# A change to a kernel

A Trainium2 kernel in raw Bass. Each change is traced through the code before it is run; then its result is given, and at the end why.

## The inputs

From the reference program:

~~~python
kernel_name = 'mk_gnn_preln_d4_gnn_r32_1f10a5'
~~~

The reference program's inputs, by name, type and shape:

~~~text
x: float32 [3125, 32]
src: int32 [53125]
dst: int32 [53125]
edge_attr_16: float32 [53125, 16]
edge_type_20: int32 [53125]
L0_gnn_V1: float32 [8, 32, 32]
L0_gnn_a1: float32 [20, 8]
L0_gnn_loop1: float32 [32, 32]
L0_gnn_b1: float32 [32]
L0_gnn_V2: float32 [8, 32, 32]
L0_gnn_a2: float32 [20, 8]
L0_gnn_loop2: float32 [32, 32]
L0_gnn_b2: float32 [32]
L2_gnn_W1f: float32 [80, 64]
L2_gnn_b1f: float32 [64]
L2_gnn_W2f: float32 [64, 32]
L2_gnn_b2f: float32 [32]
L2_gnn_W1b: float32 [80, 64]
L2_gnn_b1b: float32 [64]
L2_gnn_W2b: float32 [64, 32]
L2_gnn_b2b: float32 [32]
L2_gnn_W1n: float32 [64, 64]
L2_gnn_b1n: float32 [64]
L2_gnn_W2n: float32 [64, 32]
L2_gnn_b2n: float32 [32]
L3_gnn_Wq: float32 [32, 32]
L3_gnn_Wk: float32 [32, 32]
L3_gnn_Wv: float32 [32, 32]
L3_gnn_Wo: float32 [32, 32]
~~~

## The kernel

This version passes the check below. Parts that the changes do not touch are left out, as marked.

~~~python
from contextlib import ExitStack
import concourse.bass as bass
from concourse import mybir
ALU = mybir.AluOpType
ACT = mybir.ActivationFunctionType
F32 = mybir.dt.float32
BF16 = mybir.dt.bfloat16
F16 = mybir.dt.float16
I32 = mybir.dt.int32
U32 = mybir.dt.uint32
AX_X = mybir.AxisListType.X
P = 128
# ... lines 13 to 19 left out
HEADS, DH = 4, 8
# ... lines 21 to 26 left out
G = 8
# ... lines 28 to 36 left out
OW = F + HEADS
BANK = 512
# ... lines 39 to 67 left out
def build(nc, a, out):
# ... lines 69 to 88 left out
    with ctx:
# ... lines 90 to 96 left out
        s = {
            "ident": sb(ctx, "ident", [P, P]),
            "identb": sb(ctx, "identb", [P, P], BF16),
# ... lines 100 to 133 left out
def sort_edges(nc, a, s, d, sb, ps, sem):
    with ExitStack() as st:
# ... lines 136 to 142 left out
        with ExitStack() as st2:
# ... lines 144 to 159 left out
            pcnt = ps(st2, "p_counts", [P, BANK])
            pcol = ps(st2, "p_column", [P, BANK])
            pdb = ps(st2, "p_block_of_tile", [P, BANK])
# ... lines 163 to 170 left out
            with nc.Block() as block:
# ... lines 172 to 185 left out
                def _(pool):
                    pool.memset(s["ident"][:], 0.0).then_inc(consts, 1)
                    pool.memset(s["identb"][:], 0.0).then_inc(consts, 1)
# ... lines 189 to 197 left out
                    for m in (s["ident"], s["identb"]):
# ... lines 199 to 265 left out
                def _(pe):
# ... lines 267 to 269 left out
                    pe.matmul(pcnt[:, NB:2 * NB], below[0:EP, :], cnt[:], start=False, stop=True,
                              skip_group_check=True).then_inc(counts_ready, 1)
# ... lines 272 to 408 left out
def table_stage(nc, a, s, d, sb, ps, sem, st, layer, W, w_ready):
    half = R * F // 2
    y = [sb(st, f"message_rows{layer}{i}", [P, R * F]) for i in range(2)]
    pt = [ps(st, f"p_turn{layer}{i}", [P, BANK]) for i in range(2)]
    py = [[ps(st, f"p_message{layer}{i}{j}", [P, BANK]) for j in range(2)] for i in range(2)]
# ... lines 414 to 467 left out
def add_up_pass(nc, s, sb, ps, sem, name, table, index, init, finish):
    with ExitStack() as st:
# ... lines 470 to 472 left out
        acc = ps(st, f"{name}_acc", [P, 2 * BANK])
# ... lines 474 to 476 left out
        with nc.Block() as block:
# ... lines 478 to 502 left out
            def _(pe):
# ... lines 504 to 506 left out
                with pe.Fori(0, ROUNDS) as i:
                    for b in range(BUFS):
# ... lines 509 to 512 left out
                        for t in range(G):
                            col = pe.snap(regs[t], min_val=0, max_val=(NB - 1) * F)
                            last = pe.matmul(acc[:, bass.ds(col, F)], hot[b][:, t, :], rows[b][:, t, :],
                                             start=False, stop=True, skip_group_check=True)
# ... lines 517 to 520 left out
def clear_acc(pe, s, zeros, banks):
    for bank in banks:
        pe.matmul(bank, s["ones"][0:1, :], zeros[0:1, :], start=True, stop=True, skip_group_check=True)
def relational_layers(nc, a, s, d, sb, ps, sem):
    def layer(k, after, load=None, **more):
        with ExitStack() as st0:
            loop = sb(st0, f"w_loop{k}", [F + 1, F])
            loop_in = sem(st0, f"loop_in{k}")
            def init(st, acc):
# ... lines 530 to 535 left out
                def pe_part(pe):
                    pe.wait_ge(loop_in, 32)
                    for b in range(NB):
                        pe.matmul(acc[:, b * F:(b + 1) * F], s["hT"][:, b * P:(b + 1) * P], loop[:],
                                  start=(b * F % BANK == 0), stop=True, skip_group_check=True)
# ... lines 541 to 580 left out
def sum_layer(nc, a, s, d, sb, ps, sem, more):
    G, PT, bufs = 11, 3, 4
# ... lines 583 to 587 left out
    with ExitStack() as st:
        zeros = sb(st, "sum_zeros", [1, BANK])
# ... lines 590 to 595 left out
        with ExitStack() as st2:
            pt = ps(st2, "p_sum_source", [P, BANK])
# ... lines 598 to 629 left out
        with ExitStack() as st2:
# ... lines 631 to 637 left out
            acc = ps(st2, "sum_acc", [P, 2 * BANK])
            pp = [ps(st2, f"p_sum_picked{b}", [P, BANK]) for b in range(2)]
# ... lines 640 to 644 left out
            with nc.Block() as block:
# ... lines 646 to 696 left out
                def _(pe):
# ... lines 698 to 700 left out
                    clear_acc(pe, s, zeros, [acc[:, 0:BANK], acc[:, BANK:2 * BANK]])
                    regs = [pe.alloc_register(f"sum_col{t}") for t in range(G)]
                    with pe.Fori(0, rounds) as i:
                        for b in range(bufs):
# ... lines 705 to 715 left out
                            for t in range(GT):
                                col = pe.snap(regs[t], min_val=0, max_val=(NB - 1) * F)
                                pe.matmul(acc[:, bass.ds(col, F)], hot[b][:, t, :], rows[b][:, t, :],
                                          start=False, stop=True, skip_group_check=True)
                            pe.wait_ge(pick_taken, g + 1)
                            for t in range(PT):
                                col = pe.snap(regs[GT + t], min_val=0, max_val=(NB - 1) * F)
                                for k in range(3):
                                    last = pe.matmul(acc[:, bass.ds(col, F)], hotb[b][:, t, :],
                                                     picked[b % 2][:, (3 * t + k) * F:(3 * t + k + 1) * F],
                                                     start=False, stop=True, skip_group_check=True)
# ... lines 727 to 731 left out
def flow_front(nc, a, s, sb, sem, st):
    f = {
# ... lines 734 to 740 left out
        "zeros": sb(st, "flow_zeros", [1, BANK]),
# ... lines 742 to 790 left out
def flow_layer(nc, a, s, d, sb, ps, sem, front):
    G = 4
    rounds = T // G // BUFS
    stage = stages(rounds)
    with ExitStack() as st:
# ... lines 796 to 798 left out
        accF = ps(st, "flow_acc_fwd", [P, 2 * BANK])
        accB = ps(st, "flow_acc_bwd", [P, 2 * BANK])
        with ExitStack() as st2:
# ... lines 802 to 811 left out
            pOT = ps(st2, "p_onehot_turned", [P, 2 * BANK], BF16)
            pXT = ps(st2, "p_x_turned", [P, BANK])
            pH = ps(st2, "p_hidden", [P, BANK])
            pQ = ps(st2, "p_dst_rows", [P, BANK])
# ... lines 816 to 822 left out
            with nc.Block() as block:
# ... lines 824 to 876 left out
                def _(act):
# ... lines 878 to 886 left out
                    def destinations(i, g, b):
                        act.wait_ge(q_done, g + 1)
                        act.copy(X[b][:, :, F:2 * F], pQ[:, 0:G * F].rearrange("p (t f) -> p t f", f=F))\
# ... lines 890 to 901 left out
                def _(pe):
# ... lines 903 to 905 left out
                    def turn_onehots(i, g, b):
                        pe.wait_ge(hot_ready, g + 1)
                        for t in range(G):
                            last = pe.transpose(pOT[:, t * P:(t + 1) * P], hot[b][:, t, :], s["identb"][:])
                        last.then_inc(ot_done, 1)
                    def pick_destinations(i, g, b, products):
# ... lines 912 to 914 left out
                        for n in products:
                            t, k = divmod(n, 3)
                            last = pe.matmul(pQ[:, t * F:(t + 1) * F], OT[:, t, :],
# ... lines 918 to 937 left out
                    def add_up(i, g, b, products):
                        if products[0] == 0:
                            pe.wait_ge(msg_ready, g + 1)
                        for n in products:
                            t, k = divmod(n, 3)
                            pe.matmul(accF[:, bass.ds(col(b, t), F)], hot[b][:, t, :], top(M[b][:])[:, k, t, 0:F],
                                      start=False, stop=True, skip_group_check=True)
                            for lo, hi in ((0, BANK), (BANK, QJ)):
                                last = pe.matmul(accB[:, lo:hi], S[b][:, t, k, :],
                                                 J[b][:, t, lo:hi], start=False, stop=True, skip_group_check=True)
# ... lines 948 to 953 left out
                    clear_acc(pe, s, zeros, [x[:, i * BANK:(i + 1) * BANK] for x in (accF, accB) for i in range(2)])
# ... lines 955 to 966 left out
        with ExitStack() as st2:
            FT = [sb(st2, f"flow_total_turned{i}", [2 * F, 4 * P]) for i in range(2)]
            HT = sb(st2, "node_hidden", [HID + 1, TURNS * 4 * P])
            px = [ps(st2, f"p_node{i}", [P, BANK]) for i in range(2)]
            po = ps(st2, "p_node_out", [P, 2 * BANK])
# ... lines 972 to 975 left out
            with nc.Block() as block:
# ... lines 977 to 998 left out
                def _(act):
                    for c in range(TURNS):
                        n = min(4, NB - 4 * c) * P
                        act.wait_ge(h_done, c + 1)
                        act.activation(HT[0:HID, 4 * P * c:4 * P * c + n], po[0:HID, (c % 2) * BANK:(c % 2) * BANK + n],
# ... lines 1004 to 1009 left out
                def _(pe):
# ... lines 1011 to 1025 left out
                    for c in range(TURNS):
# ... lines 1027 to 1032 left out
                        pe.matmul(po[0:HID, (c % 2) * BANK:(c % 2) * BANK + n], Wn1[:], FT[c % 2][:, 0:n],
# ... lines 1034 to 1040 left out
def attention_layer(nc, a, s, d, out, sb, ps, sem):
    with ExitStack() as st:
        q = sb(st, "att_q_parts", [P, 3, NB * F])
        Wo = sb(st, "att_wo", [F, F])
        tmax = sb(st, "tile_max", [P, T, HEADS])
        O = sb(st, "tile_sums", [P, T, OW])
        pick = sb(st, "att_pick", [3 * G * HEADS, G * HEADS, P], BF16)
        negb = sb(st, "att_mask_bias", [P, 1])
        w_in = sem(st, "att_weights_in")
        with ExitStack() as st2:
# ... lines 1051 to 1053 left out
            pt = [ps(st2, f"p_att_turn{i}", [P, BANK]) for i in range(2)]
            pp = [ps(st2, f"p_att_qkv{i}", [P, BANK]) for i in range(2)]
# ... lines 1056 to 1058 left out
            with nc.Block() as block:
                @block.gpsimd
                def _(pool):
                    pool.memset(pick[:], 0.0).then_inc(pre, 1)
                    for k in range(3):
                        pool.wait_ge(pre, k + 1)
                        pool.affine_select(out=pick[:], in_=pick[:], compare_op=ALU.not_equal, fill=1.0,
                                           base=-k * G * HEADS, pattern=[[-1, G * HEADS], [0, P]],
# ... lines 1067 to 1106 left out
        with ExitStack() as st2:
# ... lines 1108 to 1114 left out
            sc = [sb(st2, f"att_scores{b}", [P, 3, G, HEADS]) for b in range(BUFS)]
            partT = [sb(st2, f"att_parts_turned{b}", [3 * G * HEADS, P], BF16) for b in range(BUFS)]
            gap = sb(st2, "att_gap", [P, G, HEADS])
            msg = [sb(st2, f"att_messages{b}", [P, 3, G, OW]) for b in range(BUFS)]
            tm = [sb(st2, f"att_tile_max{b}", [P, 3, G, HEADS]) for b in range(BUFS)]
            pOT = ps(st2, "p_att_onehot", [P, 2 * BANK], BF16)
            pQ = ps(st2, "p_att_rows", [P, BANK])
            pP = ps(st2, "p_att_parts", [P, 2 * BANK], BF16)
            pR = [ps(st2, f"p_att_scores{t}", [P, BANK]) for t in range(PR)]
            pO = ps(st2, "p_att_sums", [P, BANK])
# ... lines 1125 to 1134 left out
            with nc.Block() as block:
# ... lines 1136 to 1147 left out
                def _(dve):
# ... lines 1149 to 1157 left out
                    def scores(i, g, b):
# ... lines 1159 to 1161 left out
                        v.done(dve.tensor_tensor(prod[:], pQ[:, 0:G * F].rearrange("p (t f) -> p t f", f=F),
# ... lines 1163 to 1167 left out
                    def maxima(i, g, b, tiles):
                        if tiles[0] == 0:
                            dve.wait_ge(max_kept, g + 1)
                        for t in tiles:
                            dve.wait_ge(score_done, g * G + t + 1)
                            dve.tensor_reduce(tm[b][:, 0, t, :], pR[t % PR][:].rearrange("p (h e) -> p h e", h=HEADS),
# ... lines 1174 to 1177 left out
                    def gaps(i, g, b):
                        dve.wait_ge(rows_done, g + 1)
                        dve.tensor_tensor(gap[:], sc[b][:, 0], pO[:, 0:G * HEADS].rearrange("p (t h) -> p t h", h=HEADS),
                                          ALU.subtract).then_inc(gap_ready, 1)
                    def messages(i, g, b):
                        dve.wait_ge(e_ready, g + 1)
                        v = Steps(dve, mst, g * 2)
                        v.done(dve.tensor_tensor(msg[b][:, 0, :, 0:F].rearrange("p t (h e) -> p t h e", e=DH),
                                                 KV[b][:, :, F:2 * F].rearrange("p t (h e) -> p t h e", e=DH),
                                                 msg[b][:, 0, :, F:OW].unsqueeze(3).to_broadcast([P, G, HEADS, DH]),
# ... lines 1188 to 1196 left out
                        stage(maxima, i, k, 2, range(G // 2, G))
                        stage(maxima_parts, i, k, 2)
                    pipeline(dve, ROUNDS, step, 3)
                @block.scalar
                def _(act):
                    def masks(i, g, b):
                        act.wait_ge(ot_done, g + 1)
                        flat = lambda x: x[:].rearrange("p t e -> p (t e)")
                        act.copy(flat(OT[b]), pOT[:]).then_inc(ot_copied, 1)
                        act.activation(flat(away[b]), pOT[:], ACT.Identity, scale=-NEG, bias=negb[:, 0:1])\
                            .then_inc(ot_copied, 1)
                    def parts(i, g, b):
                        act.wait_ge(parts_turned, g + 1)
                        act.copy(partT[b][:], pP[0:3 * G * HEADS, 0:P]).then_inc(parts_copied, 1)
                    def exponentials(i, g, b):
                        act.wait_ge(gap_ready, g + 1)
                        act.activation(msg[b][:, 0, :, F:OW], gap[:], ACT.Exp).then_inc(e_ready, 1)
                    def keep_maxima(i, g, b):
                        act.wait_ge(max_ready, g * G + G + PR)
                        act.copy(tmax[:, bass.ds(g * G, G), :], tm[b][:, 0]).then_inc(max_kept, 1)
                    def keep_sums(i, g, b):
                        act.wait_ge(o_done, g + 1 + BUFS)
                        act.copy(O[:, bass.ds(g * G, G), :].rearrange("p t w -> p (t w)"), pO[:, 0:G * OW])\
                            .then_inc(o_copied, 1)
                    act.sem_inc(max_kept, BUFS)
                    def step(i, k):
                        stage(exponentials, i, k, 3)
                        stage(masks, i, k, 0)
                        stage(parts, i, k, 1)
                        stage(keep_sums, i, k, 3)
                        stage(keep_maxima, i, k, 2)
                    pipeline(act, ROUNDS, step, 3)
                @block.tensor
                def _(pe):
                    regs = [pe.alloc_register(f"att_col{t}") for t in range(G)]
                    def turn_onehots(i, g, b):
                        pe.wait_ge(hot_ready, g + 1)
                        for t in range(G):
                            last = pe.transpose(pOT[:, t * P:(t + 1) * P], hot[b][:, t, :], s["identb"][:])
                        last.then_inc(ot_done, 1)
                    def load_columns(i, g, b):
                        pe.load(regs, s["dcol"][0:1, 0, bass.ds(g * G, G)])
                    def pick_q(i, g, b, tiles):
                        if tiles[0] == 0:
                            pe.wait_ge(ot_copied, g * 2 + 2)
                        for t in tiles:
                            c = pe.snap(regs[t], min_val=0, max_val=(NB - 1) * F)
                            for k in range(3):
                                last = pe.matmul(pQ[:, t * F:(t + 1) * F], OT[b][:, t, :], top(q[:])[:, k, bass.ds(c, F)],
                                                 start=(k == 0), stop=(k == 2))
                        if tiles[-1] == G - 1:
                            last.then_inc(q_done, 1)
                    def turn_parts(i, g, b):
                        pe.wait_ge(parts_ready, g + 1)
                        pe.sem_inc(go_pe, 1)
                        pe.transpose(pP[0:3 * G * HEADS, 0:P], top(sc[b][:].rearrange("p k t h -> p (k t h)")),
                                     s["identb"][:]).then_inc(parts_turned, 1)
                    def masked_scores(i, g, b, t):
                        if t == 0:
                            pe.wait_ge(parts_copied, g + 1)
                        pe.wait_ge(max_ready, g * G + t + 1)
                        r = pR[t % PR][:].rearrange("p (h e) -> p h e", h=HEADS)
                        pe.matmul(r, s["identb"][:], away[b][:, t, :].unsqueeze(1).to_broadcast([P, HEADS, P]),
                                  start=True, stop=False, skip_group_check=True)
                        for h in range(HEADS):
                            last = pe.matmul(r[:, h, :], pick[:, t * HEADS + h, :], partT[b][:],
                                             start=False, stop=True, skip_group_check=True)
                        last.then_inc(score_done, 1)
                    def pick_maxima(i, g, b):
                        pe.wait_ge(tparts_ready, g + 1)
                        pe.wait_ge(o_copied, g + 1)
                        for t in range(G):
                            for k in range(3):
                                last = pe.matmul(pO[:, t * HEADS:(t + 1) * HEADS], OT[b][:, t, :],
                                                 top(tm[b][:])[:, k, t, :], start=(k == 0), stop=(k == 2))
                        last.then_inc(rows_done, 1)
                    def add_up(i, g, b):
                        pe.wait_ge(mparts_ready, g + 1)
                        for t in range(G):
                            for k in range(3):
# ... lines 1277 to 1293 stand in the diff
                        stage(turn_parts, i, k, 1)
                        stage(load_columns, i, k, 0)
                    pipeline(pe, ROUNDS, step, 3)
        with ExitStack() as st2:
            begin = sb(st2, "block_begins", [P, T])
            end = sb(st2, "block_ends", [P, T])
            dblk = sb(st2, "tile_blocks", [1, T + 1])
            edge = sb(st2, "block_edges", [1, 2 * T])
            m1 = sb(st2, "max_so_far", [P, HEADS, T])
            m2 = sb(st2, "max_of_block", [P, HEADS, T])
            w = sb(st2, "tile_weight", [P, T, HEADS])
            den = sb(st2, "softmax_sum", [P, NB, HEADS])
            att = sb(st2, "attended", [P, NB, F])
            aT = sb(st2, "attended_turned", [F, NP_])
            keep = sb(st2, "block_goes_on", [P, T])
            anyt = sb(st2, "any_tile_rows", [P, NB])
            a3 = sb(st2, "block_sums", [P, NB, OW])
            pa = ps(st2, "p_any_tile", [P, BANK])
            pt = [ps(st2, f"p_att_t{i}", [P, BANK]) for i in range(2)]
            po = ps(st2, "p_att_out", [P, 2 * BANK])
            vs, e_ready, rep, gap, wexp, att_ready, turned, taken, o_done, x_ready, x_out = (
                sem(st2, f"join_{n}") for n in ("steps", "edges_ready", "replicated", "gap_ready", "exp_ready",
                                                "att_ready", "turned", "taken", "out_done",
                                                "x_ready", "x_out"))
            O4 = O[:, :, 0:F].rearrange("p t (h e) -> p t h e", e=DH)
            with nc.Block() as block:
                @block.vector
                def _(dve):
                    v = Steps(dve, vs)
                    v.done(dve.tensor_tensor(s["x"][:], s["x"][:], s["h"][:], ALU.add))
                    v.done(dve.tensor_copy(dblk[:, 0:T], s["dcol"][:, 1, :]))
                    v.done(dve.memset(edge[:], NEG))
                    v.done(dve.tensor_tensor(edge[:, 1:T], dblk[:, 1:T], dblk[:, 0:T - 1], ALU.not_equal))
                    v.done(dve.tensor_scalar(edge[:, 1:T], edge[:, 1:T], NEG, None, ALU.mult))
                    dve.tensor_copy(edge[:, T:2 * T - 1], edge[:, 1:T]).then_inc(e_ready, 1)
                    dve.wait_ge(rep, 1)
                    v.done(dve.tensor_copy(begin[:], po[:, 0:T]))
                    v.done(dve.tensor_copy(end[:], po[:, BANK:BANK + T]))
                    v.done(dve.tensor_scalar(keep[:], begin[:], 0.0, None, ALU.is_equal))
                    v.done(dve.tensor_copy(anyt[:], pa[:, 0:NB]))
                    for h in range(HEADS):
                        last = dve.tensor_tensor_scan(m1[:, h, :], begin[:], tmax[:, :, h], 2 * NEG, ALU.add, ALU.max)
                    v.done(last)
                    for h in range(HEADS):
                        last = dve.tensor_tensor_scan(m2[:, h, ::-1], end[:, ::-1], m1[:, h, ::-1], 2 * NEG,
                                                      ALU.add, ALU.max)
                    v.done(last)
                    dve.tensor_tensor(w[:], tmax[:], m2[:].rearrange("p h t -> p t h"), ALU.subtract).then_inc(gap, 1)
                    dve.wait_ge(wexp, 1)
                    for lo in range(0, T, T // 2):
                        sl = slice(lo, lo + T // 2)
                        dve.tensor_tensor(O4[:, sl], O4[:, sl], w[:, sl].unsqueeze(3)
                                          .to_broadcast([P, T // 2, HEADS, DH]), ALU.mult)
                        v.done(dve.tensor_tensor(O[:, sl, F:OW], O[:, sl, F:OW], w[:, sl], ALU.mult))
                    for c in range(OW):
                        last = dve.tensor_tensor_scan(O[:, :, c], keep[:], O[:, :, c], 0.0, ALU.mult, ALU.add)
                    v.done(last)
                    regs = [dve.alloc_register(f"last_tile{r}") for r in range(NB)]
                    dve.load(regs, s["last_tile"][:])
                    flat = O[:].rearrange("p t w -> p (t w)")
                    for b in range(NB):
                        at = dve.snap(regs[b], min_val=0, max_val=(T - 1) * OW)
                        last = dve.tensor_scalar(a3[:, b, :], flat[:, bass.ds(at, OW)], anyt[:, b:b + 1], None, ALU.mult)
                    v.done(last)
                    v.done(dve.tensor_scalar(den[:], a3[:, :, F:OW], 1.0e-16, None, ALU.max))
                    v.done(dve.reciprocal(den[:], den[:]))
                    dve.tensor_tensor(att[:].rearrange("p b (h e) -> p b h e", e=DH),
                                      a3[:, :, 0:F].rearrange("p b (h e) -> p b h e", e=DH),
                                      den[:].unsqueeze(3).to_broadcast([P, NB, HEADS, DH]), ALU.mult)\
                        .then_inc(att_ready, 1)
                    for c in range(TURNS):
                        n = min(4, NB - 4 * c) * P
                        dve.wait_ge(turned, c + 1)
                        dve.tensor_copy(aT[:, 4 * P * c:4 * P * c + n], pt[c % 2][0:F, 0:n]).then_inc(taken, 1)
                    dve.wait_ge(o_done, 1)
                    dve.tensor_tensor(s["x"][:], po[:, 0:NB * F], s["x"][:], ALU.add).then_inc(x_ready, 1)
                @block.scalar
                def _(act):
                    act.wait_ge(gap, 1)
                    act.activation(w[:], w[:], ACT.Exp).then_inc(wexp, 1)
                @block.tensor
                def _(pe):
# ... lines 1376 to 1378 left out
                    pe.matmul(po[:, BANK:BANK + T], s["ones"][0:1, :], edge[:, T:2 * T], start=True, stop=True)\
# ... lines 1380 to 1418 left out
~~~

## The check

Each version is built for the chip and then run in the instruction-level simulator with its race detector on. The run must end, and the outputs must be finite and agree with the reference within bounds. A version can fail by a data race, a semaphore race, a deadlock, NaN or inf, wrong values, a read of memory that it has not written, or a refusal by the build. The simulator fills memory that was never written with NaN and refuses most reads of bytes that still belong to an earlier tile.

## Change 1, to the kernel above

~~~diff
--- before.py
+++ after.py
@@ -1277,17 +1277,25 @@
                                 last = pe.matmul(pO[:, t * OW:(t + 1) * OW], hot[b][:, t, :], top(msg[b][:])[:, k, t, :],
                                                  start=(k == 0), stop=(k == 2))
                         last.then_inc(o_done, 1)
+                    def stay_busy():
+                        pe.matmul(pP[:].bitcast(F32)[:, 0:BANK // 2], s["identb"][0:3 * G * HEADS, :], pick[:, 0:2, :],
+                                  start=True, stop=True, skip_group_check=True)
                     pe.sem_inc(o_done, BUFS)
                     pe.sem_inc(o_copied, 1)
                     pe.sem_inc(max_ready, PR)
                     def step(i, k):
                         for t in range(G // 2):
+                            if t:
+                                stay_busy()
                             stage(masked_scores, i, k, 2, t)
+                            stay_busy()
                             if t == G // 2 - 1:
                                 stage(pick_maxima, i, k, 3)
                             stage(pick_q, i, k, 1, (2 * t, 2 * t + 1))
                         for t in range(G // 2, G):
+                            stay_busy()
                             stage(masked_scores, i, k, 2, t)
+                            stay_busy()
                             if t == G // 2 + 1:
                                 stage(turn_onehots, i, k, 0)
                         stage(add_up, i, k, 3)
~~~

### Trace

1. One hunk, on the PE queue of the attention main loop.
 - New `stay_busy()`: a matmul into `pP[:].bitcast(F32)[:, 0:BANK // 2]`, reading `identb[0:96, :]` and `pick[:, 0:2, :]`.
 - First half of the step: a call before `masked_scores` when t is non-zero, and one after it for every t.
 - Second half: a call before and after each `masked_scores`.
 - No semaphore, tile or register is added.

2. Are the shapes legal? G = 8 and HEADS = 4, so 3·G·HEADS = 96. `pick` is [96, 32, 128] BF16. The stationary operand is [96, 128] and the moving operand is [96, 2, 128], or 256 columns, so the output is 128 partitions by 256 fp32. Both operands start at partition 0, are BF16 and lie in SBUF. `pP` is [128, 1024] BF16, 2048 bytes per partition; viewed as F32 it is 512 columns, of which 0:256 are bytes 0 to 1023, inside one bank. The Trainium skill's PSUM page limits a matmul to one bank and 512 fp32 columns, which holds. The moving operand has two free dims against one in the output; the element counts match at 256. No printed line shows a builder check on dim count, so a small residue stays.

3. Are the inputs written? `pick` is set by gpsimd (`memset`, then `affine_select`) in an earlier `nc.Block()`, and it belongs to the outer stack `st`, so it outlives that block. `masked_scores` already reads every row of it. `identb` is built in `sort_edges` and is already read by the transposes here. Neither is rewritten in the printed part of this loop.

4. Who else uses `pP`? `turn_parts` transposes into `pP[0:96, 0:P]`, bytes 0 to 255, and `parts` on ScalarE copies those bytes into `partT[b]`, then increments `parts_copied`. The new matmul covers the same bytes. Can it land between transpose and copy, or beside the copy?

5. First trips, with stage offset d meaning group g = step − d. Step 0: `masked_scores` is not due, and the fillers write `pP` with nothing live in it. Step 1: fillers first; near the end `turn_parts` handles g = 0. After it come only `load_columns` and the end of the step. Step 2 starts at t = 0, where `if t:` suppresses the leading call. `masked_scores` for g = 0 runs `pe.wait_ge(parts_copied, g + 1)`, needing 1, which is the ScalarE copy of group 0. Only then is the first filler issued.

6. Middle trip, step 10: `turn_parts` fills `pP` for g = 9. Step 11 begins with `masked_scores` for g = 9 at t = 0, waiting for `parts_copied` ≥ 10. Copies increment in order on one engine, so 10 means copy 9 has finished. All later fillers of step 11 precede the transpose for g = 10 in the PE queue. The omitted `if t:` at t = 0 is exactly what keeps the window closed.

7. Last trips, N groups: `turn_parts` for g = N − 1 sits in step N, and step N + 1 performs `masked_scores` for that group with its wait. Step N + 2 has fillers without `masked_scores`, but `pP` has no remaining reader. The bodies of `pipeline` and `stage` are left out; the offsets passed in printed calls give this arrangement.

8. Filler followed by transpose, both on PE: the PSUM page states matmuls start and complete in program order and their PSUM writes land in issue order. The filler's `start=True` clears the bank's written bits. The transpose of 2-byte elements overwrites and never accumulates, so no filler value joins `parts`. Its 128-column unit-step output has an even count, so every pair fills an aligned word.

9. Bank conflict with another tile? `pP` occupies a full 2 KiB bank, so `pQ`, `pO`, `pR` and `pOT` are elsewhere. Two engines meet in `pP` only through `parts`, which steps 5 to 7 order against the fillers.

10. Accumulation groups nearby: `pick_q` finishes k = 0 to 2 inside each tile before returning, and `masked_scores` ends all heads before the next filler. Those groups also lie in other banks, so clearing bits in `pP` leaves them alone.

11. Could a wait cycle form? The filler waits on nothing and signals nothing; existing increments stay on their own matmuls. `last` inside each stage is local, so no increment moves to a filler.

12. Weighing: the riskiest access is the first filler after `turn_parts`, closed by `pe.wait_ge(parts_copied, g + 1)` at t = 0. What remains is builder acceptance of the 256-column output against the [2, 128] operand. The forecast is a pass.

Verdict before the run: it passes the check (chance of passing: 86 in 100).

### Result

The version passed the check. It also gave the right result on a Trainium2 chip.

## Why change 1 passed

A near version failed with a data race:

~~~text
PsumBankConflict: PSUM bank conflict (core 0): DVE READ(p_att_rows) and the earlier PE WRITE(p_att_rows) both use PSUM bank 1, partitions 0-31, and nothing orders them: the earlier instruction is PE instruction #11670 and engine DVE is only synchronized with PE instructions through #11654.
Prior Instruction I-10151 :  PE Matmult out=[dt.float32@p_att_rows_set+256:[[512, 128], [1, 256]]] in=[dt.bfloat16@att_pick_set:[[4096, 96], [1, 256]], dt.bfloat16@identb_set:[[128, 96], [1, 128]]] start_tensor_calc=True stop_tensor_calc=True tile_size=(128, 128) tile_position=(0, 0) 
[cut]
~~~

From that version to this one:

~~~diff
--- before.py
+++ after.py
@@ -1279,5 +1279,5 @@
                         last.then_inc(o_done, 1)
                     def stay_busy():
-                        pe.matmul(pQ[:, BANK // 2:BANK], s["identb"][0:3 * G * HEADS, :], pick[:, 0:2, :],
+                        pe.matmul(pP[:].bitcast(F32)[:, 0:BANK // 2], s["identb"][0:3 * G * HEADS, :], pick[:, 0:2, :],
                                   start=True, stop=True, skip_group_check=True)
                     pe.sem_inc(o_done, BUFS)
@@ -1286,5 +1286,6 @@
                     def step(i, k):
                         for t in range(G // 2):
-                            stay_busy()
+                            if t:
+                                stay_busy()
                             stage(masked_scores, i, k, 2, t)
                             stay_busy()
~~~

The weak point is `pP`. `turn_parts` transposes into it and ScalarE's `parts` copies it out, while the filler writes bytes 0 to 1023 of the same bank. `turn_parts` for a group is followed in the next step by t = 0, where `if t:` drops the leading filler. There `masked_scores` executes `pe.wait_ge(parts_copied, g + 1)` before the first filler, so the copy is finished. The remaining fillers of that step precede the next transpose on PE, and the PSUM page says PE writes land in issue order. In the fill and drain steps, where `masked_scores` is not due, no copy of `pP` is pending.

The near version wrote `pQ[:, BANK // 2:BANK]`. The message shows that filler, at offset 256 of `p_att_rows`, unordered against a DVE read of the same bank. The reader is likely the product in `scores`, which takes `pQ[:, 0:G * F]`; the message does not name the instruction. Columns differ, but the deciding rule, from the skill page and the message alike, is bank and partition quadrant. In the second half of the step the fillers follow `pick_q`'s `q_done` on PE, and no printed wait between them names that read; the `parts_ready` wait in `turn_parts` comes only at the end of the step. Hunk 1 moves the filler to `pP`, and hunk 2 removes the filler that would have come before the `parts_copied` wait. `pP` with that leading filler kept: not run.

The trace in hindsight. The forecast was right. Steps 5 and 6 decided it: the leading filler is absent at t = 0, and `masked_scores` waits for `parts_copied` before the first filler is issued. The recounts hold: 96 contraction rows, 256 output columns, 2048 bytes for `pP`, and a transpose region of 256 bytes. The pass settles the doubt left in step 2, that the builder might refuse a [2, 128] operand against 256 output columns; the near version's message already prints that operand as one run of 256. Step 7 rested on the left-out bodies of `pipeline` and `stage`, and step 3 spoke only of printed writers. The chip result is a separate run and also came out right.

To carry over. When a filler matmul is given a borrowed PSUM tile, find every other-engine reader or writer of that whole bank, whatever columns it uses. Then check that each filler issued after the tile's real write also stands behind the wait on that reader or writer.
